# Query rotary embedding moved from ScalarE half-swaps and a GpSimd multiply to a VectorE multiply plus partition-swapping DMAs, with a double-buffered attention output

A Trainium2 kernel in raw Bass, reviewed for correctness before it was run.

## The reference

~~~python
import numpy as np
import jax
import jax.numpy as jnp
def _softmax(x, axis=-1):
    return jax.nn.softmax(x, axis=axis)
def _gelu(x):
    return jax.nn.gelu(x, approximate=True)
def _silu(x):
    return jax.nn.silu(x)
def _sigmoid(x):
    return jax.nn.sigmoid(x)
def _layernorm(x, axis=-1, eps=1e-05):
    m = jnp.mean(x, axis=axis, keepdims=True)
    v = jnp.var(x, axis=axis, keepdims=True)
    return (x - m) / jnp.sqrt(v + eps)
def _scatter_add(tgt, idx, src, axis=0):
    return tgt.at[idx].add(src)
def _segment_sum(src, seg, n):
    return jax.ops.segment_sum(src, seg, n)
kernel_name = 'mk_sandwich_d1_jaxref_r8_2a0493'
def setup_inputs(seed: int=0):
    np.random.seed(seed)
    _w = jnp.asarray
    def _L0_attn_setup():
        import jax, jax.numpy as jnp
        import numpy as np
        B, N, E = (2, 256, 256)
        H, D = (16, 128)
        BASE = 10000.0
        def rope(t, offset=0):
            d = t.shape[-1]
            pos = jnp.arange(t.shape[1], dtype=jnp.float32) + offset
            inv = BASE ** (-jnp.arange(0, d, 2, dtype=jnp.float32) / d)
            ang = pos[:, None] * inv[None, :]
            cos = jnp.cos(ang)[None, :, None, :]
            sin = jnp.sin(ang)[None, :, None, :]
            t1, t2 = (t[..., :d // 2], t[..., d // 2:])
            return jnp.concatenate([t1 * cos - t2 * sin, t2 * cos + t1 * sin], axis=-1)
        key = jax.random.key(seed)
        ks = jax.random.split(key, 6)
        s = lambda k, shape, fan: jax.random.normal(k, shape, jnp.float32) / np.sqrt(fan)
        return {'x': jax.random.normal(ks[0], (B, N, E), jnp.float32), 'Wq': s(ks[1], (H * D, E), E), 'Wkv': s(ks[2], (2 * D, E), E), 'Wkvh': s(ks[3], (2 * H, E), E), 'Wg': s(ks[4], (2 * H, E), E), 'Wout': s(ks[5], (E, H * D), H * D)}
    _L0_attn_in = _L0_attn_setup()
    def _L0_ffn_setup():
        import jax, jax.numpy as jnp
        import numpy as np
        B, S, D = (4, 512, 256)
        E, K, I, J = (8, 2, 176, 704)
        CAP_FACTOR = 1.25
        STD = 0.02
        def _moe_routed(x_flat, router, w_up_gate, w_down):
            T, d = x_flat.shape
            logits = jnp.einsum('td,de->te', x_flat, router)
            topk_logits, sel = jax.lax.top_k(logits, K)
            cw = jax.nn.softmax(topk_logits, axis=-1).astype(x_flat.dtype)
            C = int(np.ceil(T * K / E * CAP_FACTOR))
            e_flat = sel.reshape(-1)
            oh = jax.nn.one_hot(e_flat, E, dtype=jnp.int32)
            pos_all = jnp.cumsum(oh, axis=0) - oh
            pos = jnp.take_along_axis(pos_all, e_flat[:, None], axis=1)[:, 0]
            valid = pos < C
            safe_pos = jnp.where(valid, pos, C)
            tok = jnp.repeat(jnp.arange(T), K)
            buf = jnp.zeros((E, C, d), x_flat.dtype).at[e_flat, safe_pos].set(x_flat[tok], mode='drop')
            gate_up = jnp.einsum('ecd,edm->ecm', buf, w_up_gate)
            gate, up = jnp.split(gate_up, [I], axis=-1)
            h = jax.nn.silu(gate) * up
            out_buf = jnp.einsum('eci,eid->ecd', h, w_down)
            gathered = out_buf[e_flat, jnp.minimum(safe_pos, C - 1)]
            gathered = gathered * valid[:, None].astype(x_flat.dtype)
            w = cw.reshape(-1)
            y = jnp.zeros((T, d), x_flat.dtype).at[tok].add(w[:, None] * gathered)
            return y
        def _shared_mlp(x_flat, shared_w_up_gate, shared_w_down):
            gu = jnp.einsum('td,dm->tm', x_flat, shared_w_up_gate)
            gate, up = jnp.split(gu, [J], axis=-1)
            return jnp.einsum('tm,md->td', jax.nn.silu(gate) * up, shared_w_down)
        key = jax.random.key(seed)
        kx, kr, ku, kd, ksu, ksd = jax.random.split(key, 6)
        x = jax.random.normal(kx, (B, S, D), dtype=jnp.float32)
        router = STD * jax.random.truncated_normal(kr, -3, 3, (D, E), dtype=jnp.float32)
        w_up_gate = STD * jax.random.truncated_normal(ku, -3, 3, (E, D, 2 * I), dtype=jnp.float32)
        w_down = STD * jax.random.truncated_normal(kd, -3, 3, (E, I, D), dtype=jnp.float32)
        shared_w_up_gate = STD * jax.random.truncated_normal(ksu, -3, 3, (D, 2 * J), dtype=jnp.float32)
        shared_w_down = STD * jax.random.truncated_normal(ksd, -3, 3, (J, D), dtype=jnp.float32)
        return {'x': x, 'router': router, 'w_up_gate': w_up_gate, 'w_down': w_down, 'shared_w_up_gate': shared_w_up_gate, 'shared_w_down': shared_w_down}
    _L0_ffn_in = _L0_ffn_setup()
    _d = {'L0_attn_x': _L0_attn_in['x'], 'L0_attn_Wq': _L0_attn_in['Wq'], 'L0_attn_Wkv': _L0_attn_in['Wkv'], 'L0_attn_Wkvh': _L0_attn_in['Wkvh'], 'L0_attn_Wg': _L0_attn_in['Wg'], 'L0_attn_Wout': _L0_attn_in['Wout'], 'L0_ffn_router': _L0_ffn_in['router'], 'L0_ffn_w_up_gate': _L0_ffn_in['w_up_gate'], 'L0_ffn_w_down': _L0_ffn_in['w_down'], 'L0_ffn_shared_w_up_gate': _L0_ffn_in['shared_w_up_gate'], 'L0_ffn_shared_w_down': _L0_ffn_in['shared_w_down']}
    _x0 = _d['L0_attn_x']
    _d['L0_attn_x'] = jax.random.normal(jax.random.fold_in(jax.random.key(seed), 1), (4, 512, 256), dtype=_x0.dtype)
    del _x0
    return _d
def reference(L0_attn_x, L0_attn_Wq, L0_attn_Wkv, L0_attn_Wkvh, L0_attn_Wg, L0_attn_Wout, L0_ffn_router, L0_ffn_w_up_gate, L0_ffn_w_down, L0_ffn_shared_w_up_gate, L0_ffn_shared_w_down):
    def _L0_attn_ref(x, Wq, Wkv, Wkvh, Wg, Wout):
        import jax, jax.numpy as jnp
        import numpy as np
        B, N, E = (2, 256, 256)
        H, D = (16, 128)
        BASE = 10000.0
        def rope(t, offset=0):
            d = t.shape[-1]
            pos = jnp.arange(t.shape[1], dtype=jnp.float32) + offset
            inv = BASE ** (-jnp.arange(0, d, 2, dtype=jnp.float32) / d)
            ang = pos[:, None] * inv[None, :]
            cos = jnp.cos(ang)[None, :, None, :]
            sin = jnp.sin(ang)[None, :, None, :]
            t1, t2 = (t[..., :d // 2], t[..., d // 2:])
            return jnp.concatenate([t1 * cos - t2 * sin, t2 * cos + t1 * sin], axis=-1)
        b, n, _ = x.shape
        q = (x @ Wq.T).reshape(b, n, H, D)
        kv = x @ Wkv.T
        kv_head = x @ Wkvh.T
        g = x @ Wg.T
        log_f = jnp.concatenate([jnp.zeros((b, 1, 2 * H), jnp.float32), jax.nn.log_sigmoid(g)], axis=1)
        log_f_cumsum = jnp.cumsum(log_f, axis=1)[:, :-1]
        kv_head = kv_head * jnp.exp(log_f_cumsum)
        kv_head = jnp.cumsum(kv_head, axis=1)
        kp, vp = (kv[..., :D], kv[..., D:])
        kh, vh = (kv_head[..., :H], kv_head[..., H:])
        k = jnp.einsum('bnd,bnh->bnhd', kp, kh)
        v = jnp.einsum('bnd,bnh->bnhd', vp, vh)
        q = rope(q)
        k = rope(k)
        scale = 1.0 / np.sqrt(D)
        scores = jnp.einsum('bnhd,bmhd->bhnm', q, k) * scale
        mask = jnp.tril(jnp.ones((n, n), bool))
        scores = jnp.where(mask[None, None], scores, -jnp.inf)
        p = jax.nn.softmax(scores, axis=-1)
        o = jnp.einsum('bhnm,bmhd->bnhd', p, v).reshape(b, n, H * D)
        return o @ Wout.T
    def _L0_ffn_ref(x, router, w_up_gate, w_down, shared_w_up_gate, shared_w_down):
        import jax, jax.numpy as jnp
        import numpy as np
        B, S, D = (4, 512, 256)
        E, K, I, J = (8, 2, 176, 704)
        CAP_FACTOR = 1.25
        STD = 0.02
        def _moe_routed(x_flat, router, w_up_gate, w_down):
            T, d = x_flat.shape
            logits = jnp.einsum('td,de->te', x_flat, router)
            topk_logits, sel = jax.lax.top_k(logits, K)
            cw = jax.nn.softmax(topk_logits, axis=-1).astype(x_flat.dtype)
            C = int(np.ceil(T * K / E * CAP_FACTOR))
            e_flat = sel.reshape(-1)
            oh = jax.nn.one_hot(e_flat, E, dtype=jnp.int32)
            pos_all = jnp.cumsum(oh, axis=0) - oh
            pos = jnp.take_along_axis(pos_all, e_flat[:, None], axis=1)[:, 0]
            valid = pos < C
            safe_pos = jnp.where(valid, pos, C)
            tok = jnp.repeat(jnp.arange(T), K)
            buf = jnp.zeros((E, C, d), x_flat.dtype).at[e_flat, safe_pos].set(x_flat[tok], mode='drop')
            gate_up = jnp.einsum('ecd,edm->ecm', buf, w_up_gate)
            gate, up = jnp.split(gate_up, [I], axis=-1)
            h = jax.nn.silu(gate) * up
            out_buf = jnp.einsum('eci,eid->ecd', h, w_down)
            gathered = out_buf[e_flat, jnp.minimum(safe_pos, C - 1)]
            gathered = gathered * valid[:, None].astype(x_flat.dtype)
            w = cw.reshape(-1)
            y = jnp.zeros((T, d), x_flat.dtype).at[tok].add(w[:, None] * gathered)
            return y
        def _shared_mlp(x_flat, shared_w_up_gate, shared_w_down):
            gu = jnp.einsum('td,dm->tm', x_flat, shared_w_up_gate)
            gate, up = jnp.split(gu, [J], axis=-1)
            return jnp.einsum('tm,md->td', jax.nn.silu(gate) * up, shared_w_down)
        b, s, d = x.shape
        x_flat = x.reshape(b * s, d)
        routed = _moe_routed(x_flat, router, w_up_gate, w_down)
        shared = _shared_mlp(x_flat, shared_w_up_gate, shared_w_down)
        return (routed + shared).reshape(b, s, d)
    x = L0_attn_x
    x = x + _layernorm(_L0_attn_ref(_layernorm(x, axis=-1), L0_attn_Wq, L0_attn_Wkv, L0_attn_Wkvh, L0_attn_Wg, L0_attn_Wout), axis=-1)
    x = x + _layernorm(_L0_ffn_ref(_layernorm(x, axis=-1), L0_ffn_router, L0_ffn_w_up_gate, L0_ffn_w_down, L0_ffn_shared_w_up_gate, L0_ffn_shared_w_down), axis=-1)
    return x
_drawn_inputs = setup_inputs
def setup_inputs(seed=0):
    import zlib
    import numpy as np
    out = dict(_drawn_inputs(seed))
    spreads = {}
    factors = {}
    for name, (base, spread) in spreads.items():
        noise = np.random.default_rng([zlib.crc32(name.encode()), seed]).standard_normal(out[name].shape)
        drawn = base * np.exp(spread * noise) if base else spread * noise
        out[name] = jnp.asarray(drawn.astype(out[name].dtype))
    for name, factor in factors.items():
        out[name] = (out[name] * factor).astype(out[name].dtype)
    return out
~~~

## The kernel before

This version passed the check below.

Parts that the change does not touch are left out, as marked.

~~~python
from contextlib import ExitStack
import numpy as np
import concourse.bass as bass
from concourse import mybir
F32 = mybir.dt.float32
F32R = mybir.dt.float32r
BF16 = mybir.dt.bfloat16
U32 = mybir.dt.uint32
ALU = mybir.AluOpType
ACT = mybir.ActivationFunctionType
AX = mybir.AxisListType
P = 128
EPS = 1e-5
NT = 4
ROW_AT = [0, 128, 384, 768]
COL_AT = [0, 512, 896, 1152]
PACKED = 1280
S_BANKS = [[3], [2, 0], [1]]
PT_BANKS = [[0], [1, 3], [2]]
def s_slot(nt):
    return {3: (0, 0), 2: (1, 0), 0: (1, 384), 1: (2, 0)}[nt]
def pt_slot(mt):
    return {0: (0, 0), 1: (1, 0), 3: (1, 384), 2: (0, 0)}[mt]
def decoder_layer(nc, x, wq, w0, wout, cos_t, sin_t, ident, causal, before, iota8,
                  router, w_up, w_dn, sw_up, sw_dn, out, dims):
    B, SEQ, H, D, E, NE, NS, CAP, HID, SHID = dims
    T = B * SEQ
    TILES = T // P
    TPB = SEQ // P
    EO = E // P
    UNITS = H * B
    H2 = HID - P
    UPW = 3 * P - (P - 64 - H2)
    SCALE = float(1.0 / np.sqrt(D))
    WCH = 4
    WC = H // WCH
    ST = CAP // P
    HC = CAP // 2
    SH = -(-SHID // P)
    SHW = [min(P, SHID - i * P) for i in range(SH)]
    SKIP = 8192.0
    BIG = 3e38
    SQ = 32
    kvh_dram = nc.dram_tensor("kvh_rows", [B * 2 * H, SEQ], F32).ap()
    inv_dram = nc.dram_tensor("inverse_sums", [UNITS, SEQ], F32).ap()
    xg_dram = nc.dram_tensor("slot_inputs", [NE * CAP, E], F32).ap()
    yg_dram = nc.dram_tensor("slot_outputs", [NE * CAP, E], F32).ap()
    x_v = x.rearrange("(b t p) e -> b p t e", p=P, t=TPB)
    out_v = out.rearrange("(b t p) e -> b p t e", p=P, t=TPB)
    with ExitStack() as ctx:
        def sem(name):
            return ctx.enter_context(nc.semaphore(name))
        ps = [ctx.enter_context(nc.psum_tensor(f"ps{i}", [P, 512], F32)) for i in range(8)]
# ... lines 54 to 58 left out
        KB = 1024
        SLAB = 207 * KB
        ctx.enter_context(nc.sbuf_tensor("slab", [P, SLAB // 4], F32))
        def place(name, at, shape, dt=F32):
            return nc.alloc_sbuf_tensor_at(name, [P] + list(shape), dt, offset=slab0 + at)
        X_AT, XT_HI, XT_LO, Y_AT = 0, 16 * KB, 32 * KB, 48 * KB
        R1 = 64 * KB
        R2 = R1 + 40 * KB
        PT_AT = R2 + 72 * KB
        ROPE = PT_AT + 10 * KB
# ... lines 69 to 81 left out
        y_sb = place("y_sb", Y_AT, [TILES, E])
        q_sw = place("q_sw", Y_AT, [SEQ])
        q_cos = place("q_cos", Y_AT + 2 * KB, [SEQ])
        kh_row = place("kh_row", Y_AT + 4 * KB, [2, SEQ])
        q_hi = place("q_hi", Y_AT + 8 * KB, [2, SEQ], F32R)
        k_hi = place("k_hi", Y_AT + 12 * KB, [2, SEQ], F32R)
        wq_hi = place("wq_hi", R1, [H, EO, D], F32R)
        wq_lo = place("wq_lo", R1 + 16 * KB, [H, EO, D], F32R)
        wq_raw = place("wq_raw", R1 + 16 * KB, [H, EO * D])
        kt = place("kt", R1 + 32 * KB, [T])
        wo_hi = place("wo_hi", R2, [H, E], F32R)
        wo_lo = place("wo_lo", R2 + 16 * KB, [H, E], F32R)
        wo_raw = place("wo_raw", R2 + 16 * KB, [H, E])
        vp = place("vp", R2 + 32 * KB, [TILES, D])
        q_lo = place("q_lo", R2 + 40 * KB, [2, SEQ], F32R)
        k_lo = place("k_lo", R2 + 44 * KB, [2, SEQ], F32R)
        prob = place("prob", R2 + 48 * KB, [2, PACKED])
        inv_row = place("inv_row", R2 + 58 * KB, [2, SEQ])
        o_t = place("o_t", R2 + 62 * KB, [SEQ])
        o_hi = place("o_hi", R2 + 64 * KB, [2, SEQ], F32R)
        o_lo = place("o_lo", R2 + 68 * KB, [2, SEQ], F32R)
        pt = place("pt", PT_AT, [2, PACKED])
        rope_sb = place("rope_sb", ROPE, [2 * SEQ])
        cos_sb, sin_sb = rope_sb[:, 0:SEQ], rope_sb[:, SEQ:2 * SEQ]
        xn = place("xn", R2 + 48 * KB, [2, TPB, E])
        f_t, kvh_t, fcum_t, hc_t, ones_t = (
            place(n, R2 + 56 * KB + k * 2 * KB, [SEQ])[:, :] for k, n in enumerate(("f_t", "kvh_t", "fcum_t", "hc_t", "ones_t")))
        causal_f = place("causal_f", R2 + 66 * KB, [P])
        before_f = place("before_f", R2 + 66 * KB + 512, [P])
        w0_raw = place("w0_raw", R2 + 67 * KB, [EO, 3 * P])
        w0_hi = place("w0_hi", PT_AT, [EO, 3 * P], F32R)
        w0_lo = place("w0_lo", PT_AT + 5 * KB, [EO, 3 * P], F32R)
        xn2 = place("xn2", R1, [TILES, E])
        GR = 20
# ... lines 116 to 124 left out
        WN = 2 * EO * UPW
# ... lines 126 to 131 left out
        sw_raw = [place("sw_raw0", SW0, [EO, 2 * SHID])[:, :, :]]
        at = R2
        sdn_sb = place("sdn_sb", at, [2, SH, E])
        at += 2 * SH * E * 4
# ... lines 136 to 151 left out
        LO = 64
# ... lines 153 to 189 left out
        dve_c = sem("dve_c")
        w0_hi_ready, w0_split, rt_hi_ready, consts_made = (
            sem("w0_hi_ready"), sem("w0_split"), sem("rt_hi_ready"), sem("consts_made"))
        var_ready, std_ready, xn_ready = sem("var_ready"), sem("std_ready"), sem("xn_ready")
        xt_psum, xt_hi_ready, xt_lo_ready = sem("xt_psum"), sem("xt_hi_ready"), sem("xt_lo_ready")
        k_psum, k_swapped, k_cos_ready, k_sin_ready, kt_ready = (
            sem("k_psum"), sem("k_swapped"), sem("k_cos_ready"), sem("k_sin_ready"), sem("kt_ready"))
        gate_psum, gate_copied, v_psum = sem("gate_psum"), sem("gate_copied"), sem("v_psum")
        v_ready = sem("v_ready")
        f_ready, hc_ready, vcol_psum, vcol_ready = sem("f_ready"), sem("hc_ready"), sem("vcol_psum"), sem("vcol_ready")
        wq_hi_ready, wq_ready, wo_hi_ready, wo_ready = (
            sem("wq_hi_ready"), sem("wq_ready"), sem("wo_hi_ready"), sem("wo_ready"))
        q_psum, q_swapped, q_cos_ready, q_sin_ready, q_sum_ready, q_hi_ready, q_ready = (
            sem("q_psum"), sem("q_swapped"), sem("q_cos_ready"), sem("q_sin_ready"), sem("q_sum_ready"),
            sem("q_hi_ready"), sem("q_ready"))
        kh_scaled, kh_hi_ready, kh_ready = sem("kh_scaled"), sem("kh_hi_ready"), sem("kh_ready")
        s_psum, max_ready, exp_ready, inv_ready = sem("s_psum"), sem("max_ready"), sem("exp_ready"), sem("inv_ready")
        inv_stored, inv_row_in = ([sem(f"{n}{r}") for r in range(2)] for n in ("inv_stored", "inv_row_in"))
        pt_psum, pt_first_ready, pt_rest_ready = sem("pt_psum"), sem("pt_first_ready"), sem("pt_rest_ready")
        o_psum, o_ready, o_hi_ready, o_lo_ready = sem("o_psum"), sem("o_ready"), sem("o_hi_ready"), sem("o_lo_ready")
        proj_psum, acc_copied, y_psum, y_taken = sem("proj_psum"), sem("acc_copied"), sem("y_psum"), sem("y_taken")
        y_n_ready, x2_ready = sem("y_n_ready"), sem("x2_ready")
        xt2_psum, xt2_hi, xt2_lo = sem("xt2_psum"), sem("xt2_hi"), sem("xt2_lo")
        var2_ready, std2_ready, shift_ready = sem("var2_ready"), sem("std2_ready"), sem("shift_ready")
        xn2_ready, out_normed = sem("xn2_ready"), sem("out_normed")
        zeros_made, slots_cleared = sem("zeros_made"), sem("slots_cleared")
# ... lines 216 to 235 left out
        LAST_LN = [(b * TPB, (b + 1) * TPB) for b in range(B - 1)] + [(t, t + 2) for t in (TILES - 4, TILES - 2)]
# ... lines 237 to 244 left out
        WQ_STEP = {WCH * c - 5: c for c in range(2, WC)}
        WO_STEP = {max(0, WCH * c - 2): c for c in range(WC)}
# ... lines 247 to 249 left out
        XG_BANKS = [(0, 0), (1, 1), (2, None)]
        XG_W = 4 * P
# ... lines 252 to 255 left out
        YO_BANKS = [(0, 2), (2, 2), (4, 1)]
# ... lines 257 to 262 left out
        GROUPS = [tuple(range(B - 1)), (B - 1,)]
        LOGIT_BANKS = [(4, 5, 3), (6,)]
        TOKEN_BANK = [6, 7]
        POS_AT = 384
# ... lines 267 to 279 left out
        def _(sp):
# ... lines 281 to 305 left out
            def spread_inverse(i):
# ... lines 307 to 310 left out
                if i >= 2:
                    sp.wait_ge(o_ready, i - 1)
                sp.dma_start(inv_row[:, i % 2, :], inv_dram[i:i + 1, :].to_broadcast([P, SEQ])) \
                    .then_inc(inv_row_in[i % 2], 16)
# ... lines 315 to 322 left out
            for i in range(UNITS):
# ... lines 324 to 331 left out
                if i + 2 < UNITS:
                    spread_inverse(i + 2)
            sp.wait_ge(proj_psum, UNITS)
            sp.dma_start(sdn_sb[:], sw_dn).then_inc(sdn_in, 16)
            sp.sem_inc(yo_stored, 16)
# ... lines 337 to 377 left out
        def _(act):
            act.dma_start(cos_sb, cos_t).then_inc(rope_in, 16)
            act.dma_start(sin_sb, sin_t).then_inc(rope_in, 16)
            act.dma_start(wq_raw[:, 0:WCH, :].rearrange("p h (o d) -> p h o d", o=EO),
                          wq[0:WCH].rearrange("h p o d -> p h o d")).then_inc(wq_in[0], 16)
# ... lines 383 to 386 left out
            def head_of(b):
                for o in range(EO):
                    act.wait_ge(xt_psum, b * EO + o + 1)
                    act.copy(xt_hi[:, o, tok(b)], ps[first_turn_bank(b, o)][:]).then_inc(xt_hi_ready, 1)
            def gates_of(b):
                act.wait_ge(gate_psum, b + 1)
                rows, src = slice(2 * H * b, 2 * H * (b + 1)), ps[gate_bank(b)]
                act.copy(kvh_t[rows, :], src[0:2 * H, :])
                act.copy(f_t[rows, :], src[2 * H:4 * H, :]).then_inc(gate_copied, 1)
            def swapped_keys(b):
                act.wait_ge(k_psum, b + 1)
                if b:
                    act.wait_ge(kt_ready, b)
                act.mul(q_sw[0:64, :], ps[0][64:128, :], -SCALE)
                act.mul(q_sw[64:128, :], ps[0][0:64, :], -SCALE).then_inc(k_swapped, 1)
            def values_of(b):
                act.wait_ge(v_psum, b + 1)
                act.copy(vp[:, b * TPB:(b + 1) * TPB, :], ps[7][:]).then_inc(v_ready, 1)
            def head_of_wq(c):
                act.wait_ge(wq_in[c], 16)
                act.copy(wq_hi[:, c * WCH:(c + 1) * WCH, :, :].rearrange("p h o d -> p (h o d)"),
                         wq_raw[:, c * WCH:(c + 1) * WCH, :].rearrange("p h n -> p (h n)")).then_inc(wq_hi_ready, 1)
            def head_of_wo(c):
                act.wait_ge(wo_in[c], 16)
                act.copy(wo_hi[:, c * WCH:(c + 1) * WCH, :].rearrange("p h e -> p (h e)"),
                         wo_raw[:, c * WCH:(c + 1) * WCH, :].rearrange("p h e -> p (h e)")).then_inc(wo_hi_ready, 1)
            std_of(0)
# ... lines 414 to 424 left out
            head_of(3)
            gates_of(2)
            values_of(1)
            head_of_wq(0)
            gates_of(3)
            swapped_keys(2)
            act.wait_ge(gate_copied, B)
            act.activation(f_t, f_t, ACT.Sigmoid).then_inc(f_ready, 1)
            values_of(2)
            swapped_keys(3)
            head_of_wq(1)
            def swap_q(i):
                act.wait_ge(q_psum, i + 1)
                act.wait_ge(q_ready, i) if i else act.wait_ge(kt_ready, B)
                act.copy(q_sw[0:64, :], ps_qo[64:128, :])
                act.copy(q_sw[64:128, :], ps_qo[0:64, :]).then_inc(q_swapped, 1)
            def exps(i, groups=range(3)):
                for k in groups:
                    tiles = S_BANKS[k]
                    act.wait_ge(max_ready, 3 * i + (k + 1))
                    if i >= 2:
                        act.wait_ge(pt_psum, 3 * (i - 1))
                    for nt in tiles:
                        bank, at = s_slot(nt)
                        w = P * (nt + 1)
                        ins = act.activation(prob[:, i % 2, ROW_AT[nt]:ROW_AT[nt] + w], ps_s[bank][:, at:at + w], ACT.Exp,
                                             scale=-1.0, bias=neg_max[:, i % 2, nt:nt + 1], accum_out=row_sum[:, i % 2, nt:nt + 1])
                    ins.then_inc(exp_ready, 1)
# ... lines 453 to 459 left out
            def head_of_keys(i):
                act.wait_ge(kh_scaled, i + 1)
                if i >= 2:
                    act.wait_ge(s_psum, 3 * (i - 1))
                act.copy(k_hi[:, i % 2, :], kh_row[:, i % 2, :]).then_inc(kh_hi_ready, 1)
            def head_of_queries(i):
                act.wait_ge(q_sum_ready, i + 1)
                if i >= 2:
                    act.wait_ge(s_psum, 3 * (i - 1))
                act.copy(q_hi[:, i % 2, :], q_sw[:]).then_inc(q_hi_ready, 1)
            def head_of_output(i):
                act.wait_ge(o_ready, i + 1)
                if i >= 2:
                    act.wait_ge(proj_psum, i - 1)
                act.copy(o_hi[:, i % 2, :], o_t[:]).then_inc(o_hi_ready, 1)
            def copy_gathered(b):
                act.wait_ge(proj_psum, H * (b + 1))
                for eh in range(EO):
                    act.copy(acc_t[:, eh, tok(b)], ps_acc[eh][:]).then_inc(acc_copied, 1)
            def deviations(b, k):
                act.wait_ge(var2_ready, 2 * b + k + 1)
                act.activation(std[:, b * TPB:(b + 1) * TPB], mv[:, b * TPB:(b + 1) * TPB, 1], ACT.Sqrt,
                               bias=eps_sb[:, 0:1]).then_inc(std2_ready, 1)
            def x_normed(b):
                act.wait_ge(shift_ready, b + 1)
                act.wait_ge(q_psum, UNITS)
                for t in range(TPB):
                    g = b * TPB + t
                    act.activation(xn2[:, g, :], x_sb[:, g, :], ACT.Identity, scale=rstd[:, g:g + 1],
                                   bias=shift[:, g:g + 1]).then_inc(xn2_ready, 1)
            def turned_head(b):
                for o in range(EO):
                    act.wait_ge(xt2_psum, b * EO + o + 1)
                    act.copy(xt_hi[:, o, tok(b)], ps[turn_bank(b, o)][:]).then_inc(xt2_hi, 1)
            def silus(j, tiles=range(SH)):
                for i in tiles:
                    act.wait_ge(s_psum_g, 2 * (j * SH + i) + 1)
                    act.activation(s_sg[0:SHW[i], i, :], ps[2 * i][0:SHW[i], :], ACT.Silu).then_inc(s_silu, 1)
            def logits_copied(g):
                act.wait_ge(logit_psum, g + 1)
                for n, bank in enumerate(LOGIT_BANKS[g]):
                    ins = act.copy(logit_rows[32 * n:32 * (n + 1), :], ps[bank][0:32, :])
                ins.then_inc(logit_copied, 1)
            swap_q(0)
# ... lines 504 to 551 left out
            def first_sum(j):
                for half in range(2):
                    act.wait_ge(sy_psum, 2 * j + half + 1)
                    t = j * TPB + 2 * half
                    act.copy(y_sb[:, t:t + 2, :].rearrange("p t e -> p (t e)"), ps[6 + half][:]).then_inc(sy_taken, 1)
            logits_copied(0)
            deviations(B - 1, 0)
# ... lines 559 to 573 left out
            def expert_head(e):
                for k, (bank, dst) in enumerate(XG_BANKS):
                    act.wait_ge(xg_psum, 3 * e + (k + 1))
                    act.copy(xg_dst(xg_hi, dst), xg_src(bank)).then_inc(xg_hi_ready, 1)
            def expert_steps(e0, last):
                for r in range(2):
# ... lines 580 to 590 left out
                    for k, (t0, n) in enumerate(YO_BANKS):
                        act.wait_ge(yo_psum, 3 * e + (k + 1))
                        act.copy(yo[:, t0:t0 + n, :], ps[6 + k % 2][:, 0:n * E]).then_inc(yo_ready, 1)
            def down_head(e, r):
                act.wait_ge(dn_in[r], 8 * (e - r) + 16)
                act.copy(dn_hi, dn_sb[:, r, 0, :])
                act.copy(dn2_both[0:LO, :], dn_sb[0:LO, r, 1, :])
                act.copy(dn2_both[LO:LO + H2, :], dn_sb[0:H2, r, 1, :]).then_inc(dn_hi_ready, 1)
            act.sem_inc(yo_ready, 3)
            expert_head(0)
# ... lines 601 to 614 left out
        def _(pe):
# ... lines 616 to 651 left out
            turn_x(2)
            gates(1)
            keys(1)
            turn_x(3)
            gates(2)
            values(1)
            gates(3)
            keys(2)
            values(2)
            keys(3)
            def queries(i):
                if i:
                    pe.wait_ge(q_swapped, i)
                    pe.wait_ge(q_cos_ready, i)
                if i >= 4:
                    pe.wait_ge(o_ready, i - 3)
                if i < H and i % WCH == 0:
                    pe.wait_ge(wq_ready, i // WCH + 1)
                h, b = head(i), batch(i)
                three_pass(pe, ps_qo[:], lambda o: wq_hi[:, h, o, :], lambda o: wq_lo[:, h, o, :],
                           lambda o: xt_hi[:, o, tok(b)], lambda o: xt_lo[:, o, tok(b)]).then_inc(q_psum, 1)
            def scores(i, groups=range(3)):
                pe.wait_ge(q_ready, i + 1)
                pe.wait_ge(kh_ready, i + 1)
                r = i % 2
# ... lines 677 to 694 left out
                        pe.wait_ge(pt_rest_ready, 2 * i - 1)
                    if k == 2:
                        pe.wait_ge(pt_first_ready, i + 1)
                    for mt in PT_BANKS[k]:
                        bank, at = pt_slot(mt)
                        for nt in range(mt, NT):
                            src = ROW_AT[nt] + mt * P
                            dst = at + (nt - mt) * P
                            ins = pe.transpose(ps_pt[bank][:, dst:dst + P], prob[:, i % 2, src:src + P], id_f[:])
                    ins.then_inc(pt_psum, 1)
            def weigh_values(i):
                n = min(i + 4, UNITS)
                pe.wait_ge(q_swapped, n)
                pe.wait_ge(q_cos_ready, n)
                if i:
                    pe.wait_ge(o_ready, i)
                b = batch(i)
                for k, tiles in enumerate(PT_BANKS):
                    pe.wait_ge(pt_rest_ready, 2 * i + k) if k else pe.wait_ge(pt_first_ready, i + 1)
                    for mt in tiles:
                        cols = slice(COL_AT[mt], COL_AT[mt] + SEQ - mt * P)
                        ins = pe.matmul(ps_qo[:, mt * P:SEQ], vp[:, b * TPB + mt, :], pt[:, i % 2, cols],
                                        start=(mt == 0), stop=(mt == PT_BANKS[-1][-1]))
                ins.then_inc(o_psum, 1)
            def gather_output(i):
# ... lines 720 to 722 left out
                if b == 0 and h % WCH == 0:
                    pe.wait_ge(wo_ready, h // WCH + 1)
                pe.wait_ge(o_lo_ready, i + 1)
                for eh in range(EO):
                    es = slice(eh * P, (eh + 1) * P)
                    for j, (w, o_) in enumerate(((wo_hi, o_hi), (wo_lo, o_hi), (wo_hi, o_lo))):
                        ins = pe.matmul(ps_acc[eh][:], w[:, h, es], o_[:, r, :],
                                        start=(h == 0 and j == 0), stop=(h == H - 1 and j == 2))
                ins.then_inc(proj_psum, 1)
            def turn_back(b):
                pe.wait_ge(acc_copied, EO * (b + 1))
# ... lines 734 to 916 left out
        def _(dve):
# ... lines 918 to 938 left out
            def normalize_x(b):
                inverse_std(b, std_ready, b + 1)
                dve.wait_ge(var_ready, (b + 1) * TPB)
                for t in range(TPB):
                    g = b * TPB + t
                    dve.tensor_scalar(xn[:, b % 2, t, :], x_sb[:, g, :], mv[:, g, 0:1], rstd[:, g:g + 1],
                                      ALU.subtract, ALU.mult).then_inc(xn_ready, 1)
            def rest_of(b):
                for o in range(EO):
                    dve.wait_ge(xt_hi_ready, b * EO + o + 1)
                    dve.tensor_tensor(xt_lo[:, o, tok(b)], ps[first_turn_bank(b, o)][:],
                                      xt_hi[:, o, tok(b)].bitcast(F32), ALU.subtract).then_inc(xt_lo_ready, 1)
            def cos_of_keys(b):
                if b:
# ... lines 953 to 956 left out
            def roped_keys(b):
                dve.wait_ge(k_cos_ready, b + 1)
                dve.wait_ge(k_sin_ready, b + 1)
                dve.tensor_tensor(kt[:, tok(b)], q_cos[:], q_sw[:], ALU.add).then_inc(kt_ready, 1)
            def stats_of_x(b):
                dve.wait_ge(x_in[b], 16)
                mean_var(b, x_sb, var_ready)
            def factors():
                dve.memset(fcum_t[:, 0:1], 1.0)
                dve.wait_ge(f_ready, 1)
                done(dve.tensor_tensor_scan(fcum_t[:, 1:SEQ], f_t[:, 0:SEQ - 1], ones_t[:, 0:SEQ - 1], 1.0,
                                            ALU.mult, ALU.mult))
                done(dve.tensor_tensor(kvh_t, kvh_t, fcum_t, ALU.mult))
                dve.tensor_tensor_scan(hc_t, ones_t, kvh_t, 0.0, ALU.mult, ALU.add).then_inc(hc_ready, 1)
            stats_of_x(0)
            normalize_x(0)
# ... lines 973 to 981 left out
            rest_of(2)
            roped_keys(0)
            normalize_x(3)
            cos_of_keys(1)
            rest_of(3)
            roped_keys(1)
            cos_of_keys(2)
            roped_keys(2)
            factors()
            cos_of_keys(3)
            roped_keys(3)
            def cos_q(i):
                dve.wait_ge(q_swapped, i + 1)
                dve.tensor_tensor(q_cos[:], ps_qo[:], cos_sb, ALU.mult).then_inc(q_cos_ready, 1)
            def maxima(i, groups=range(3)):
                for k in groups:
                    dve.wait_ge(s_psum, 3 * i + (k + 1))
                    for nt in S_BANKS[k]:
                        bank, at = s_slot(nt)
                        s_ = ps_s[bank][:, at:at + P * (nt + 1)]
                        ins = dve.tensor_tensor_reduce(s_, s_, causal_row[:, (NT - 1 - nt) * P:], 1.0, BIG, ALU.add, ALU.min,
                                                       neg_max[:, i % 2, nt:nt + 1])
                    ins.then_inc(max_ready, 1)
            def rest_turned(i):
                col = batch(i) * H + head(i)
                if i >= 2:
                    dve.wait_ge(o_psum, i - 1)
                for k in (1, 2):
                    dve.wait_ge(pt_psum, 3 * i + (k + 1))
                    for mt in PT_BANKS[k]:
                        bank, at = pt_slot(mt)
                        w = SEQ - mt * P
                        ins = dve.tensor_scalar(pt[:, i % 2, COL_AT[mt]:COL_AT[mt] + w], ps_pt[bank][:, at:at + w],
                                                vcol[:, mt, col:col + 1], None, ALU.mult)
                    ins.then_inc(pt_rest_ready, 1)
            def rest_of_keys(i):
                dve.wait_ge(kh_hi_ready, i + 1)
                dve.tensor_tensor(k_lo[:, i % 2, :], kh_row[:, i % 2, :], k_hi[:, i % 2, :].bitcast(F32), ALU.subtract) \
                    .then_inc(kh_ready, 1)
            def divide_output(i):
                dve.wait_ge(o_psum, i + 1)
                dve.wait_ge(inv_row_in[i % 2], 16 * (i // 2 + 1))
                if i:
                    dve.wait_ge(o_lo_ready, i)
                dve.tensor_tensor(o_t[:], ps_qo[:], inv_row[:, i % 2, :], ALU.mult).then_inc(o_ready, 1)
            def inverses(i):
                dve.wait_ge(exp_ready, 3 * i + 3)
                if i >= 2:
                    dve.wait_ge(inv_stored[i % 2], 16 * (i // 2))
                done(dve.reciprocal(row_inv[:, i % 2, :, 0], row_sum[:, i % 2, :]))
                dve.transpose(inv_t[:, i % 2, :, :].rearrange("p t c -> p (t c)"),
                              row_inv[:, i % 2, :, :].rearrange("p t c -> p (t c)")).then_inc(inv_ready, 1)
            def take_back(b):
                dve.wait_ge(y_psum, b + 1)
                for half in range(2):
                    dve.tensor_copy(y_back[:, half, tok(b)], ps_acc[half][:]).then_inc(y_taken, 1)
            def stats_for_ln(t0, t1, src):
# ... lines 1039 to 1047 left out
            def normalize_y(b):
# ... lines 1049 to 1051 left out
                for t in range(TPB):
                    g = b * TPB + t
                    ins = dve.tensor_scalar(y_tile(b, t), y_tile(b, t), mv[:, g, 0:1], rstd[:, g:g + 1],
                                            ALU.subtract, ALU.mult)
                ins.then_inc(y_n_ready, 1)
            def stats_of_x2(b):
# ... lines 1058 to 1066 left out
            def rest_of_turned(b):
                for o in range(EO):
                    dve.wait_ge(xt2_hi, b * EO + o + 1)
                    dve.tensor_tensor(xt_lo[:, o, tok(b)], ps[turn_bank(b, o)][:], xt_hi[:, o, tok(b)].bitcast(F32),
                                      ALU.subtract).then_inc(xt2_lo, 1)
            def split_shared(n):
                dve.wait_ge(sw_in, 16 * (n + 1))
                dve.tensor_copy(sw_hi, sw_raw[n]).then_inc(sw_split_hi, 1)
                dve.wait_ge(sw_split_hi, n + 1)
                dve.tensor_tensor(sw_lo, sw_raw[n], sw_hi.bitcast(F32), ALU.subtract).then_inc(sw_split, 1)
            dve.wait_ge(consts_made, 1)
            cos_q(0)
# ... lines 1079 to 1087 left out
            for i in range(UNITS):
# ... lines 1089 to 1112 left out
                if i == UNITS - 3:
                    dve.wait_ge(q_psum, UNITS)
                    dve.wait_ge(kh_ready, UNITS)
                    split_shared(0)
# ... lines 1117 to 1167 left out
            def shared_hidden(j, tiles=range(SH)):
                for i in tiles:
# ... lines 1170 to 1172 left out
                    dve.tensor_tensor(s_hid[0:w, j % 2, i, :], s_sg[0:w, i, :], ps[2 * i + 1][0:w, :],
                                      ALU.mult).then_inc(s_hid_ready, 1)
            def shared_sum(j, halves=range(2)):
                for half in halves:
# ... lines 1177 to 1209 left out
            def expert_rest(e):
                for k, (bank, o) in enumerate(XG_BANKS):
                    dve.wait_ge(xg_hi_ready, 3 * e + (k + 1))
                    dve.tensor_tensor(xg_dst(xg_lo, o), xg_src(bank), xg_dst(xg_hi, o).bitcast(F32),
                                      ALU.subtract).then_inc(xg_ready, 1)
            def expert_steps(e0, last):
                for r in range(2):
                    e = e0 + r
                    for c in range(2):
# ... lines 1219 to 1221 left out
                        dve.wait_ge(gu_psum, 3 * m + 2)
                        dve.tensor_tensor(hid[:, c, :], sg[:, c, :], ps[4][:, 0:HC], ALU.mult).then_inc(gu_free, 1)
                        dve.wait_ge(gu_free, 2 * m + 3)
                        dve.tensor_copy(hid_hi[:, cs], hid[:, c, :]).then_inc(hid_hi_ready, 1)
                        dve.wait_ge(hid_hi_ready, 2 * m + 1)
                        dve.tensor_tensor(hid_lo[:, cs], hid[:, c, :], hid_hi[:, cs].bitcast(F32),
                                          ALU.subtract).then_inc(hid_ready, 1)
                        dve.wait_ge(silu_ready, 2 * m + 2)
                        dve.tensor_tensor(hid2[0:H2, c, :], sg2[0:H2, c, :], ps[5][64:64 + H2, 0:HC],
                                          ALU.mult).then_inc(gu_free, 1)
                        dve.wait_ge(gu_free, 2 * m + 4)
                        dve.tensor_copy(hid2_both[0:H2, cs], hid2[0:H2, c, :]).then_inc(hid_hi_ready, 1)
                        dve.wait_ge(hid_hi_ready, 2 * m + 2)
                        dve.tensor_tensor(hid2_both[LO:LO + H2, cs], hid2[0:H2, c, :],
                                          hid2_both[0:H2, cs].bitcast(F32), ALU.subtract).then_inc(hid_ready, 1)
                    if not (last and r == 1):
                        expert_rest(e + 1)
# ... lines 1239 to 1246 left out
            def routed_sum(pair):
                for k in range(2):
                    for t in range(2 * pair, 2 * pair + 2):
# ... lines 1250 to 1253 left out
                        dve.scalar_tensor_tensor(y_sb[:, t, :], got[:, g % GR, :], cw[:, k, t:t + 1], y_sb[:, t, :],
                                                 ALU.mult, ALU.add).then_inc(got_used, 1)
                dve.wait_ge(got_used, 4 * (pair + 1))
            def piece_stats(n):
# ... lines 1258 to 1280 left out
        def _(pool):
# ... lines 1282 to 1284 left out
            pool.wait_ge(w0_hi_ready, 1)
            pool.tensor_tensor(w0_lo[:], w0_raw[:], w0_hi[:].bitcast(F32), ALU.subtract).then_inc(w0_split, 1)
            def rest_of_wq(c):
                pool.wait_ge(wq_hi_ready, c + 1)
                hs = slice(c * WCH, (c + 1) * WCH)
                pool.tensor_tensor(wq_lo[:, hs, :, :].rearrange("p h o d -> p (h o d)"),
                                   wq_raw[:, hs, :].rearrange("p h n -> p (h n)"),
                                   wq_hi[:, hs, :, :].bitcast(F32).rearrange("p h o d -> p (h o d)"),
                                   ALU.subtract).then_inc(wq_ready, 1)
            def rest_of_wo(c):
                pool.wait_ge(wo_hi_ready, c + 1)
                hs = slice(c * WCH, (c + 1) * WCH)
                pool.tensor_tensor(wo_lo[:, hs, :].rearrange("p h e -> p (h e)"),
                                   wo_raw[:, hs, :].rearrange("p h e -> p (h e)"),
                                   wo_hi[:, hs, :].bitcast(F32).rearrange("p h e -> p (h e)"),
                                   ALU.subtract).then_inc(wo_ready, 1)
            pool.wait_ge(rope_in, 32)
            for b in range(B):
                pool.wait_ge(k_swapped, b + 1)
                pool.tensor_tensor(q_sw[:], q_sw[:], sin_sb, ALU.mult).then_inc(k_sin_ready, 1)
                if b == 0:
                    pool.wait_ge(consts_in, 4 * 16)
                    pool.wait_ge(id_in, 16)
                    pool.tensor_scalar(before_b[:], before_f[:], -1.0, None, ALU.add)
                    pool.tensor_copy(rt_hi[:], rt_raw[:]).then_inc(rt_hi_ready, 1)
                    pool.wait_ge(rt_hi_ready, 1)
                    pool.tensor_tensor(rt_lo[:], rt_raw[:], rt_hi[:].bitcast(F32), ALU.subtract)
                    pool.memset(causal_row[:, 0:SEQ - P], 0.0)
                    pool.tensor_scalar(causal_row[:, SEQ - P:], causal_f[:], -1.0, None, ALU.mult).then_inc(consts_made, 1)
                if b == 2:
                    rest_of_wq(0)
            def sin_q(i):
                pool.wait_ge(q_swapped, i + 1)
                pool.tensor_tensor(q_sw[:], q_sw[:], sin_sb, ALU.mult).then_inc(q_sin_ready, 1)
            def rotate(i):
                pool.wait_ge(q_cos_ready, i + 1)
                pool.wait_ge(q_sin_ready, i + 1)
                pool.tensor_tensor(q_sw[:], q_cos[:], q_sw[:], ALU.add).then_inc(q_sum_ready, 1)
            def rest_of_queries(i):
                pool.wait_ge(q_hi_ready, i + 1)
                pool.tensor_tensor(q_lo[:, i % 2, :], q_sw[:], q_hi[:, i % 2, :].bitcast(F32), ALU.subtract) \
                    .then_inc(q_ready, 1)
            def scale_keys(i):
                pool.wait_ge(kh_row_in[i % 2], 16 * (i // 2 + 1))
                pool.tensor_tensor(kh_row[:, i % 2, :], kt[:, tok(batch(i))], kh_row[:, i % 2, :], ALU.mult) \
                    .then_inc(kh_scaled, 1)
            def rest_of_output(i):
                pool.wait_ge(o_hi_ready, i + 1)
                pool.tensor_tensor(o_lo[:, i % 2, :], o_t[:], o_hi[:, i % 2, :].bitcast(F32), ALU.subtract) \
                    .then_inc(o_lo_ready, 1)
            def add_y(b):
                pool.wait_ge(y_n_ready, b + 1)
                xs = x_sb[:, b * TPB:(b + 1) * TPB, :].rearrange("p (o t) e -> p o (t e)", o=EO)
                pool.tensor_tensor(xs, xs, y_back[:, :, tok(b)], ALU.add).then_inc(x2_ready, 1)
            pool.wait_ge(kt_ready, B)
            sin_q(0)
            rotate(0)
            scale_keys(0)
            rest_of_queries(0)
            sin_q(1)
            rotate(1)
            scale_keys(1)
            rest_of_queries(1)
            rest_of_wq(1)
            scale_keys(2)
            sin_q(2)
            rotate(2)
            rest_of_queries(2)
            for i in range(UNITS):
                if i:
                    rest_of_output(i - 1)
                if i + 3 < UNITS:
                    scale_keys(i + 3)
                if i - 1 in WQ_STEP:
                    rest_of_wq(WQ_STEP[i - 1])
                if i - 1 in WO_STEP:
                    rest_of_wo(WO_STEP[i - 1])
                for b in range(B - 1):
                    if i == back_step(b) + 2:
                        add_y(b)
                if i + 3 < UNITS:
                    sin_q(i + 3)
                    rotate(i + 3)
                    rest_of_queries(i + 3)
            rest_of_output(UNITS - 1)
            pool.wait_ge(slots_cleared, 8 * 16)
            for g in range(len(GROUPS)):
                ts = group_tiles(g)
                pool.wait_ge(slots_ready, g + 1)
                for t in range(ts.start, ts.stop):
                    for k in range(2):
                        pool.indirect_dma_start(
                            xg_dram[:, :], bass.IndirectOffsetOnAxis(ap=at_in[:, k, t:t + 1], axis=0), xn2[:, t, :],
                            None, bounds_check=NE * CAP - 1, oob_is_err=False).then_inc(scattered, 16)
            def split_up(e, r, first):
# ... lines 1380 to 1384 left out
                pool.wait_ge(up_hi_ready, e + 1)
                pool.tensor_tensor(lo, up_raw[:, r, :, :], hi.bitcast(F32), ALU.subtract).then_inc(up_ready, 1)
            def rest_of_down(e, r):
                pool.wait_ge(dn_hi_ready, e + 1)
                pool.tensor_tensor(dn_lo, dn_sb[:, r, 0, :], dn_hi.bitcast(F32), ALU.subtract)
                pool.tensor_tensor(dn2_lo[0:H2, :], dn_sb[0:H2, r, 1, :], dn2_both[0:H2, :].bitcast(F32),
                                   ALU.subtract).then_inc(dn_ready, 1)
            pool.wait_ge(s_psum_g, 2 * B * SH)
            for e in range(NE + 1):
# ... lines 1394 to 1411 left out
def kernel(**inputs):
# ... lines 1413 to 1419 left out
    B, SEQ, E = x.shape
    D = wkv.shape[0] // 2
    H = wq.shape[0] // D
    NE, HID = w_dn.shape[:2]
    J = sw_dn.shape[0]
    NS = 2
    EO = E // 128
    CAP = int(_np.ceil(B * SEQ * 2 / NE * 1.25))
# ... lines 1428 to 1450 left out
    arrays = {
# ... lines 1452 to 1460 left out
        "iota8": _np.tile(_np.arange(NE, dtype=f32), (128, 1)),
# ... lines 1462 to 1469 left out
    args = [nc.dram_tensor(k, a.shape, _mybir.dt.from_np(a.dtype), kind="ExternalInput").ap() for k, a in arrays.items()]
    out = nc.dram_tensor("out_0_dram", (B * SEQ, E), _mybir.dt.from_np(x.dtype), kind="ExternalOutput").ap()
# ... lines 1472 to 1475 left out
~~~

## The change

The change takes work off ScalarE and GpSimd in the per-head attention loop. VectorE now multiplies the query PSUM tile by the negated sine table into `q_turn`, and two DMAs on the ScalarE queue swap its partition halves into `q_sw`, so GpSimd only adds the cosine part. The attention output `o_t` becomes a two-slot buffer that shares its bytes with `o_lo`, whose subtraction then runs in place. This frees the old `o_t` slot for `q_turn` and lets the division run one head further ahead.

~~~diff
--- before.py
+++ after.py
@@ -96,11 +96,12 @@
         q_lo = place("q_lo", R2 + 40 * KB, [2, SEQ], F32R)
         k_lo = place("k_lo", R2 + 44 * KB, [2, SEQ], F32R)
         prob = place("prob", R2 + 48 * KB, [2, PACKED])
         inv_row = place("inv_row", R2 + 58 * KB, [2, SEQ])
-        o_t = place("o_t", R2 + 62 * KB, [SEQ])
+        q_turn = place("q_turn", R2 + 62 * KB, [SEQ])
         o_hi = place("o_hi", R2 + 64 * KB, [2, SEQ], F32R)
         o_lo = place("o_lo", R2 + 68 * KB, [2, SEQ], F32R)
+        o_t = place("o_t", R2 + 68 * KB, [2, SEQ])
         pt = place("pt", PT_AT, [2, PACKED])
         rope_sb = place("rope_sb", ROPE, [2 * SEQ])
         cos_sb, sin_sb = rope_sb[:, 0:SEQ], rope_sb[:, SEQ:2 * SEQ]
         xn = place("xn", R2 + 48 * KB, [2, TPB, E])
@@ -198,10 +199,10 @@
         v_ready = sem("v_ready")
         f_ready, hc_ready, vcol_psum, vcol_ready = sem("f_ready"), sem("hc_ready"), sem("vcol_psum"), sem("vcol_ready")
         wq_hi_ready, wq_ready, wo_hi_ready, wo_ready = (
             sem("wq_hi_ready"), sem("wq_ready"), sem("wo_hi_ready"), sem("wo_ready"))
-        q_psum, q_swapped, q_cos_ready, q_sin_ready, q_sum_ready, q_hi_ready, q_ready = (
-            sem("q_psum"), sem("q_swapped"), sem("q_cos_ready"), sem("q_sin_ready"), sem("q_sum_ready"),
+        q_psum, q_swapped, q_cos_ready, q_turned, q_sum_ready, q_hi_ready, q_ready = (
+            sem("q_psum"), sem("q_swapped"), sem("q_cos_ready"), sem("q_turned"), sem("q_sum_ready"),
             sem("q_hi_ready"), sem("q_ready"))
         kh_scaled, kh_hi_ready, kh_ready = sem("kh_scaled"), sem("kh_hi_ready"), sem("kh_ready")
         s_psum, max_ready, exp_ready, inv_ready = sem("s_psum"), sem("max_ready"), sem("exp_ready"), sem("inv_ready")
         inv_stored, inv_row_in = ([sem(f"{n}{r}") for r in range(2)] for n in ("inv_stored", "inv_row_in"))
@@ -433,12 +434,12 @@
             values_of(2)
             swapped_keys(3)
             head_of_wq(1)
             def swap_q(i):
-                act.wait_ge(q_psum, i + 1)
+                act.wait_ge(q_turned, i + 1)
                 act.wait_ge(q_ready, i) if i else act.wait_ge(kt_ready, B)
-                act.copy(q_sw[0:64, :], ps_qo[64:128, :])
-                act.copy(q_sw[64:128, :], ps_qo[0:64, :]).then_inc(q_swapped, 1)
+                act.dma_start(q_sw[0:64, :], q_turn[64:128, :]).then_inc(q_swapped, 16)
+                act.dma_start(q_sw[64:128, :], q_turn[0:64, :]).then_inc(q_swapped, 16)
             def exps(i, groups=range(3)):
                 for k in groups:
                     tiles = S_BANKS[k]
                     act.wait_ge(max_ready, 3 * i + (k + 1))
@@ -470,9 +471,9 @@
             def head_of_output(i):
                 act.wait_ge(o_ready, i + 1)
                 if i >= 2:
                     act.wait_ge(proj_psum, i - 1)
-                act.copy(o_hi[:, i % 2, :], o_t[:]).then_inc(o_hi_ready, 1)
+                act.copy(o_hi[:, i % 2, :], o_t[:, i % 2, :]).then_inc(o_hi_ready, 1)
             def copy_gathered(b):
                 act.wait_ge(proj_psum, H * (b + 1))
                 for eh in range(EO):
                     act.copy(acc_t[:, eh, tok(b)], ps_acc[eh][:]).then_inc(acc_copied, 1)
@@ -660,9 +661,9 @@
             values(2)
             keys(3)
             def queries(i):
                 if i:
-                    pe.wait_ge(q_swapped, i)
+                    pe.wait_ge(q_turned, i)
                     pe.wait_ge(q_cos_ready, i)
                 if i >= 4:
                     pe.wait_ge(o_ready, i - 3)
                 if i < H and i % WCH == 0:
@@ -703,9 +704,9 @@
                             ins = pe.transpose(ps_pt[bank][:, dst:dst + P], prob[:, i % 2, src:src + P], id_f[:])
                     ins.then_inc(pt_psum, 1)
             def weigh_values(i):
                 n = min(i + 4, UNITS)
-                pe.wait_ge(q_swapped, n)
+                pe.wait_ge(q_turned, n)
                 pe.wait_ge(q_cos_ready, n)
                 if i:
                     pe.wait_ge(o_ready, i)
                 b = batch(i)
@@ -990,9 +991,13 @@
             factors()
             cos_of_keys(3)
             roped_keys(3)
             def cos_q(i):
-                dve.wait_ge(q_swapped, i + 1)
+                dve.wait_ge(q_psum, i + 1)
+                if i:
+                    dve.wait_ge(q_swapped, 32 * i)
+                    dve.wait_ge(q_sum_ready, i)
+                dve.scalar_tensor_tensor(q_turn[:], ps_qo[:], -1.0, sin_sb, ALU.mult, ALU.mult).then_inc(q_turned, 1)
                 dve.tensor_tensor(q_cos[:], ps_qo[:], cos_sb, ALU.mult).then_inc(q_cos_ready, 1)
             def maxima(i, groups=range(3)):
                 for k in groups:
                     dve.wait_ge(s_psum, 3 * i + (k + 1))
@@ -1020,11 +1025,11 @@
                     .then_inc(kh_ready, 1)
             def divide_output(i):
                 dve.wait_ge(o_psum, i + 1)
                 dve.wait_ge(inv_row_in[i % 2], 16 * (i // 2 + 1))
-                if i:
-                    dve.wait_ge(o_lo_ready, i)
-                dve.tensor_tensor(o_t[:], ps_qo[:], inv_row[:, i % 2, :], ALU.mult).then_inc(o_ready, 1)
+                if i >= 2:
+                    dve.wait_ge(proj_psum, i - 1)
+                dve.tensor_tensor(o_t[:, i % 2, :], ps_qo[:], inv_row[:, i % 2, :], ALU.mult).then_inc(o_ready, 1)
             def inverses(i):
                 dve.wait_ge(exp_ready, 3 * i + 3)
                 if i >= 2:
                     dve.wait_ge(inv_stored[i % 2], 16 * (i // 2))
@@ -1312,14 +1317,11 @@
                     pool.memset(causal_row[:, 0:SEQ - P], 0.0)
                     pool.tensor_scalar(causal_row[:, SEQ - P:], causal_f[:], -1.0, None, ALU.mult).then_inc(consts_made, 1)
                 if b == 2:
                     rest_of_wq(0)
-            def sin_q(i):
-                pool.wait_ge(q_swapped, i + 1)
-                pool.tensor_tensor(q_sw[:], q_sw[:], sin_sb, ALU.mult).then_inc(q_sin_ready, 1)
             def rotate(i):
                 pool.wait_ge(q_cos_ready, i + 1)
-                pool.wait_ge(q_sin_ready, i + 1)
+                pool.wait_ge(q_swapped, 32 * (i + 1))
                 pool.tensor_tensor(q_sw[:], q_cos[:], q_sw[:], ALU.add).then_inc(q_sum_ready, 1)
             def rest_of_queries(i):
                 pool.wait_ge(q_hi_ready, i + 1)
                 pool.tensor_tensor(q_lo[:, i % 2, :], q_sw[:], q_hi[:, i % 2, :].bitcast(F32), ALU.subtract) \
@@ -1329,26 +1331,23 @@
                 pool.tensor_tensor(kh_row[:, i % 2, :], kt[:, tok(batch(i))], kh_row[:, i % 2, :], ALU.mult) \
                     .then_inc(kh_scaled, 1)
             def rest_of_output(i):
                 pool.wait_ge(o_hi_ready, i + 1)
-                pool.tensor_tensor(o_lo[:, i % 2, :], o_t[:], o_hi[:, i % 2, :].bitcast(F32), ALU.subtract) \
+                pool.tensor_tensor(o_lo[:, i % 2, :], o_t[:, i % 2, :], o_hi[:, i % 2, :].bitcast(F32), ALU.subtract) \
                     .then_inc(o_lo_ready, 1)
             def add_y(b):
                 pool.wait_ge(y_n_ready, b + 1)
                 xs = x_sb[:, b * TPB:(b + 1) * TPB, :].rearrange("p (o t) e -> p o (t e)", o=EO)
                 pool.tensor_tensor(xs, xs, y_back[:, :, tok(b)], ALU.add).then_inc(x2_ready, 1)
             pool.wait_ge(kt_ready, B)
-            sin_q(0)
             rotate(0)
             scale_keys(0)
             rest_of_queries(0)
-            sin_q(1)
             rotate(1)
             scale_keys(1)
             rest_of_queries(1)
             rest_of_wq(1)
             scale_keys(2)
-            sin_q(2)
             rotate(2)
             rest_of_queries(2)
             for i in range(UNITS):
                 if i:
@@ -1362,9 +1361,8 @@
                 for b in range(B - 1):
                     if i == back_step(b) + 2:
                         add_y(b)
                 if i + 3 < UNITS:
-                    sin_q(i + 3)
                     rotate(i + 3)
                     rest_of_queries(i + 3)
             rest_of_output(UNITS - 1)
             pool.wait_ge(slots_cleared, 8 * 16)
~~~

## The check

The check is the build for the chip, then a run in the instruction-level simulator with its race detector on. The run must end, and the outputs must be finite and agree with the reference within bounds. The ways it can end:

A. it passes
B. a data race: two accesses to the same memory (SBUF, PSUM or DRAM) that nothing orders, a PSUM bank conflict among them
C. a semaphore race: a wait that different increments can meet, or an increment or clear that is not ordered with a wait and can change what the wait sees
D. deadlock or hang: instructions wait on each other for ever, whether the build finds the cycle, the simulator stops, or the run times out
E. NaN or inf turns up in an output or on the way
F. wrong values: finite, but they differ from the reference by more than the check allows
G. a read of memory that was never written or still holds another tile's data, or an access out of bounds
H. the build refuses the kernel: no space, an operand or instruction that the hardware rules do not allow, or a check of the builder such as low-precision accumulation
I. the chip stops the program with an error

## The review, before the run

**Rotation sign.** The old path was swap, then multiply by `sin_sb`, so rows 0:64 must hold −sin and rows 64:128 +sin. The new `q_turn[64:128]` is −t2·sin and goes to `q_sw[0:64]`. The new `q_turn[0:64]` is −t1·(−sin) and goes to `q_sw[64:128]`. Both match the reference. The `scalar_tensor_tensor` has one PSUM input, which is legal, and its argument order matches the use in `routed_sum`.

**`q_swapped` counts.** Two DMAs add 16 each per head. `rotate(i)` waits for `32 * (i + 1)` and `cos_q(i)` for `32 * i`. `swap_q(i+1)` needs `q_turned` at i+2, which needs 32·(i+1), so pairs from different heads never overlap. Safe.

**`q_sw`.** The DMA write waits `q_ready >= i`, or `kt_ready >= B` for head 0. That covers the ScalarE and GpSimd readers. Safe.

**`q_cos`.** For i ≥ 1, `q_sum_ready >= i` covers the GpSimd read. For head 0, the old `q_swapped` wait carried `kt_ready >= B`. Now only VectorE program order separates `roped_keys(3)` from the overwrite. This is a smaller doubt.

**`ps_qo`.** PE waits on both `q_turned` and `q_cos_ready`, which cover both VectorE reads. Safe.

**`o_t` over `o_lo`.** Slot r is rewritten only after `proj_psum >= i - 1`, when `gather_output(i-2)` has read `o_lo`. The in-place subtract has identical input and output addresses. `w0_raw` at 67–70 KB was consumed long before. Safe.

**`sin_sb`.** VectorE reaches it after `k_sin_ready`, which GpSimd signals only after `rope_in >= 32`. Safe.

**`q_turn`, the place that deserves the least trust.** It sits at R2 + 62 KB, 2 KB long. The setup tiles are placed at `R2 + 56 * KB + k * 2 * KB`, and `hc_t` is k = 3, so it is exactly R2 + 62 KB. The two tiles share every byte.

The old `o_t` lived there safely. Its first write needed `o_psum`, hence scores(0), hence `kh_ready`, hence key rows reloaded from `kvh_dram`. By then `hc_t` had been stored.

The first write of `q_turn` is in `cos_q(0)`. VectorE runs `factors()`, `cos_of_keys(3)`, `roped_keys(3)`, `wait_ge(consts_made, 1)`, then `cos_q(0)`, which waits only for `q_psum >= 1`. `queries(0)` has no `if i` waits; its visible wait is `wq_ready >= 1`. None of these depends on the readers of `hc_t`.

Those readers come after `hc_ready`: the DMA that stores the rows to `kvh_dram`, and the PE transposes behind `vcol_psum`. The DMA's completion reaches compute through `kh_row_in`, which GpSimd awaits in `scale_keys(0)`. That call stands after `rotate(0)`, which itself needs `q_cos_ready >= 1` from `cos_q(0)`. So the path through the reloaded key rows arrives too late to order the write.

Even if PE transposes `hc_t` before `queries(0)`, the store remains unordered. The Trainium skill's DMA page says data is known to have moved only on the full completion count, so issuing the store earlier is no protection. An overwrite in time would also corrupt key and value factors, but a race detector should report first. The store's own lines are omitted, so its source is inferred from `hc_ready` and the tensor's role.

**Deadlock.** ScalarE now waits on VectorE in `swap_q`, reversing the old edge. If VectorE waits for `exp_ready` or `kh_hi_ready` before `cos_q(i+3)` while ScalarE reaches `swap_q(i+3)` first, both stop. The loop bodies are omitted, so this stays open. The added `q_sum_ready` wait is weaker than the old chain through `q_ready`.

**Numerics, space.** The products are the same fp32 products up to sign, the DMAs copy fp32, and no new bytes extend the slab.

Chances: A 16, B 66, C 2, D 11, E 1, F 2, G 1, H 1, I 0.

Forecast: B

## The result

The version failed with a data race.

~~~text
RaceCondition: Single-core race (core 0)
WRITE(q_turn_72) without proper synchronization with prior op READ(hc_t_82) that updates kvh_stored to 16, but this WRITE only waited on kvh_stored >= 0. The prior op is SDMA packets on HWDGE queue of SP (qSPDynamicHW) engines 0,1,2,3,4,5,6,7,8,9,10,11,12,13,14,15 (#17 on engine 0).
Prior Instruction I-181 :  SP DMACopy wait:S[hc_ready]>=1 out=[dt.float32@kvh_rows_set:[[512, 128], [1, 512]]] in=[dt.float32@hc_t_82_set:[[512, 128], [1, 512]]] queue=qSPDynamicHW mode=Copy oob_is_err=True cce_op=AluOpType.bypass single_packet=False ant_dge_precooked=True  update:S[kvh_stored]+=16
Current Instruction I-7985 : DVE TensorScalarPtr wait:S[q_psum]>=1 out=[dt.float32@q_turn_72_set:[[512, 128], [1, 512]]] in=[dt.float32@ps0_set:[[512, 128], [1, 512]], -1, dt.float32@rope_sb_77_set+512:[[1024, 128], [1, 512]]] op0=AluOpType.mult reverse0=False op1=AluOpType.mult reverse1=False apply_transpose=False is_tensor_scalar_addr=False is_scalar_tensor_tensor=True is_tensor_tensor_scan=False negate_second_output=False  update:S[q_turned]++1
~~~

## The repair

A later version passed the same check. Against the failing version:

~~~diff
--- before.py
+++ after.py
@@ -90,20 +90,20 @@
         wq_raw = place("wq_raw", R1 + 16 * KB, [H, EO * D])
         kt = place("kt", R1 + 32 * KB, [T])
         wo_hi = place("wo_hi", R2, [H, E], F32R)
         wo_lo = place("wo_lo", R2 + 16 * KB, [H, E], F32R)
         wo_raw = place("wo_raw", R2 + 16 * KB, [H, E])
         vp = place("vp", R2 + 32 * KB, [TILES, D])
         q_lo = place("q_lo", R2 + 40 * KB, [2, SEQ], F32R)
         k_lo = place("k_lo", R2 + 44 * KB, [2, SEQ], F32R)
         prob = place("prob", R2 + 48 * KB, [2, PACKED])
-        inv_row = place("inv_row", R2 + 58 * KB, [2, SEQ])
-        q_turn = place("q_turn", R2 + 62 * KB, [SEQ])
+        inv_row = place("inv_row", R2 + 60 * KB, [2, SEQ])
+        q_turn = place("q_turn", R2 + 58 * KB, [SEQ])
         o_hi = place("o_hi", R2 + 64 * KB, [2, SEQ], F32R)
         o_lo = place("o_lo", R2 + 68 * KB, [2, SEQ], F32R)
         o_t = place("o_t", R2 + 68 * KB, [2, SEQ])
         pt = place("pt", PT_AT, [2, PACKED])
         rope_sb = place("rope_sb", ROPE, [2 * SEQ])
         cos_sb, sin_sb = rope_sb[:, 0:SEQ], rope_sb[:, SEQ:2 * SEQ]
         xn = place("xn", R2 + 48 * KB, [2, TPB, E])
         f_t, kvh_t, fcum_t, hc_t, ones_t = (
             place(n, R2 + 56 * KB + k * 2 * KB, [SEQ])[:, :] for k, n in enumerate(("f_t", "kvh_t", "fcum_t", "hc_t", "ones_t")))
@@ -990,18 +990,20 @@
             roped_keys(2)
             factors()
             cos_of_keys(3)
             roped_keys(3)
             def cos_q(i):
                 dve.wait_ge(q_psum, i + 1)
                 if i:
                     dve.wait_ge(q_swapped, 32 * i)
                     dve.wait_ge(q_sum_ready, i)
+                else:
+                    dve.wait_ge(kt_ready, B)
                 dve.scalar_tensor_tensor(q_turn[:], ps_qo[:], -1.0, sin_sb, ALU.mult, ALU.mult).then_inc(q_turned, 1)
                 dve.tensor_tensor(q_cos[:], ps_qo[:], cos_sb, ALU.mult).then_inc(q_cos_ready, 1)
             def maxima(i, groups=range(3)):
                 for k in groups:
                     dve.wait_ge(s_psum, 3 * i + (k + 1))
                     for nt in S_BANKS[k]:
                         bank, at = s_slot(nt)
                         s_ = ps_s[bank][:, at:at + P * (nt + 1)]
                         ins = dve.tensor_tensor_reduce(s_, s_, causal_row[:, (NT - 1 - nt) * P:], 1.0, BIG, ALU.add, ALU.min,
~~~

## Which parts matter

Each of these was run through the same check:

- only the part of the repair at lines 99 to 100 (from `inv_row = place("inv_row", R2 + 58 * KB, [2, SEQ])`) of the failing version: failed with a data race ("RaceCondition: Single-core race (core 0) / WRITE(q_cos_56) without proper synchronization with prior op READ(q_cos_56) which is DVE instruction #80, but this WRITE is only synchronized with DVE instructions through #79. / Prior Instruction I-7982 : DVE TensorTensor wait:S[k_sin_ready]>=4 out=[dt.float32@kt_63_set+1536:[[2048, 128], [1, 512]]] in=[dt.float32@q_cos_56_set:[[512, 128], [1, 512]], dt.float32@q_sw_55_set:[[512, 128], [1, 512]]] op=AluOpType.add  update:S[kt_ready]++1")
- only the part of the repair at lines 999 to 999 (from `dve.scalar_tensor_tensor(q_turn[:], ps_qo[:], -1.0, sin_sb, ALU.mult, `) of the failing version: failed with a data race, as before

## Why

`q_turn` is placed at `R2 + 62 * KB`. The setup tiles are placed at `R2 + 56 * KB + k * 2 * KB`, and `hc_t` is fourth, so k = 3 puts it at R2 + 62 KB as well. Each is 512 fp32 per partition, or 2 KB, so the two share every byte.

VectorE finishes `hc_t` in `factors()` and raises `hc_ready`. SP waits on `hc_ready` and issues the DMA that copies `hc_t` into `kvh_rows`. When that DMA ends, it adds 16 to `kvh_stored`.

Meanwhile VectorE goes on through `cos_of_keys(3)`, `roped_keys(3)` and `consts_made` to `cos_q(0)`. There the new `scalar_tensor_tensor` writes `q_turn`, with only `dve.wait_ge(q_psum, i + 1)` in front of it for head 0. `queries(0)` shows no wait that depends on the store; its only visible one is `wq_ready`.

The tool therefore reports that the write "only waited on kvh_stored >= 0" against a read that "updates kvh_stored to 16". The tile previously at that offset, `o_t`, was first written behind `o_psum`. That needs scores, and scores need key rows scaled from `kh_row`. Moving `q_turn` in brought the first write of these bytes forward past that chain.

There was a second race in the same function. The old `cos_q(0)` waited on `q_swapped`, and ScalarE's `swap_q(0)` waited on `kt_ready >= B`. That carried the end of `roped_keys(3)`'s read of `q_cos`. The new `cos_q` writes `q_cos` with no such wait for head 0.

The run with only the placement part shows it: the `q_turn` message is gone, and the write of `q_cos` is flagged against DVE instruction #80, synchronised only through #79. That prior instruction writes `kt` at offset 1536 = 3·512 and waits `k_sin_ready>=4`, so it is `roped_keys(3)`.

The run with only the other part, whose added wait is `dve.wait_ge(kt_ready, B)`, fails as before. Waiting for the last roped keys says nothing about SP's store. Both parts are needed.

The repair cures both faults.
- `q_turn` moves to R2 + 58 KB, the bytes of `kvh_t`. Every visible reader of `kvh_t` is a VectorE instruction in `factors()`, ahead of `roped_keys(3)`.
- `inv_row` moves to R2 + 60 KB, so its second row takes the bytes of `hc_t`. Its first write comes after the inverse sums, which need scores. It had to move to vacate 58 KB.
- The `else` branch orders head 0's `q_cos` write behind the last `kt_ready`.

The evidence does not split the placement part, so moving `q_turn` alone to another free region is not shown. Keeping the placement and adding `dve.wait_ge(kvh_stored, 16)` for head 0, beside the `kt_ready` wait, would order the write after SP's store, but not after the PE transposes that read `hc_t`; not run. The SP lines that store and reload the rows are left out, so the full chain that protects `inv_row` is inferred from the passing run.

## On a chip

The `hc_t` race could do harm on a chip: the Trainium skill's page "DMA: Bandwidth & Descriptors" makes only the full completion count proof that a transfer is done, so VectorE could put query products into rows still being stored to `kvh_rows`, giving wrong keys depending on timing. Whether the store would really be late is not shown. For the `q_cos` race nothing shown establishes harm, since both accesses are VectorE instructions with another VectorE instruction between them.

## The review in hindsight

The forecast and the place were right. The deciding step was to work out the placement: "`hc_t` is k = 3, so it is exactly R2 + 62 KB". The review then compared the first write of the old `o_t`, behind `o_psum`, with that of `q_turn`, behind `q_psum` alone. It also saw that the path through `kh_row_in` comes after `rotate(0)` and so cannot order `cos_q(0)`. The tool named exactly that store and that write.

There is one real flaw. On `q_cos` it wrote "Now only VectorE program order separates `roped_keys(3)` from the overwrite" and left it as "a smaller doubt". The run with only the placement part shows that this was a second failure of the same class. The review had the lines that show the lost order, though none printed says how the detector treats two accesses from one engine: the old wait on `q_swapped`, the `kt_ready` wait in `swap_q`, and no replacement when i is 0.

The deadlock doubt was left open because loop bodies are omitted. The repaired version keeps the same `swap_q` order and passes, which closes it for that version.

## What to carry to other kernels

When a tile is placed by hand over another tile's bytes, compute both byte ranges and find the earliest write of the new tenant. If a compute engine makes it, it must come after the full completion of every other reader of the bytes it overwrites, DMA stores included (an in-place instruction with identical input and output addresses may be a reader itself). A slot that was safe for a late writer need not be safe for an early one.

When a wait is replaced, list what the old wait carried through other engines, and check the first trip separately. Here an `if i:` guard left head 0 without the `kt_ready` order that `q_swapped` used to bring.
